# A change to a kernel

A Trainium2 kernel in raw Bass. Each change is traced through the code before it is run; then its result is given, and at the end why.

## The inputs

From the reference program:

~~~python
kernel_name = 'mk_gnn_preln_d1_gnn_r64_b75b6d'
_drawn_inputs = setup_inputs
def setup_inputs(seed: int=0):
    np.random.seed(seed)
    _w = jnp.asarray
    def _rec_inputs():
        import jax
        import jax.numpy as jnp
        _gk = jax.random.key(seed)
        x = -0.000202 + 1 * jax.random.normal(jax.random.fold_in(_gk, 1), (100000, 128), jnp.float32)
        src = jax.random.randint(jax.random.fold_in(_gk, 2), (50000,), 0, 100000, jnp.int32)
        dst = jax.random.randint(jax.random.fold_in(_gk, 3), (50000,), 0, 100000, jnp.int32)
        _o = jnp.argsort(dst, stable=True)
        src = src[_o]
        dst = dst[_o]
        edge_type_4 = jax.random.randint(jax.random.fold_in(_gk, 12), (50000,), 0, 4, jnp.int32)
        return (x, src, dst, edge_type_4)
    x, src, dst, edge_type_4 = _rec_inputs()
    def _L0_gnn_setup():
        import jax, jax.numpy as jnp
        import numpy as np
        N_NODES = 50000
        N_EDGES = 10000
        HIDDEN = 128
        EDGE_TYPES = 4
        key = jax.random.key(seed)
        ks = jax.random.split(key, 12)
        H, T = (HIDDEN, EDGE_TYPES)
        s1 = 1.0 / np.sqrt(2 * H)
        s2 = 1.0 / np.sqrt(H)
        return {'x': jax.random.normal(ks[0], (N_NODES, H), dtype=jnp.float32), 'edge_index': jax.random.randint(ks[1], (2, N_EDGES), 0, N_NODES, dtype=jnp.int64), 'edge_type': jax.random.randint(ks[2], (N_EDGES,), 0, T, dtype=jnp.int64), 'W1': jax.random.uniform(ks[3], (T, 2 * H, H), jnp.float32, -s1, s1), 'b1': jax.random.uniform(ks[4], (T, H), jnp.float32, -s1, s1), 'W2': jax.random.uniform(ks[5], (T, H, H), jnp.float32, -s2, s2), 'b2': jax.random.uniform(ks[6], (T, H), jnp.float32, -s2, s2), 'W_ih': jax.random.uniform(ks[7], (3 * H, H), jnp.float32, -s2, s2), 'W_hh': jax.random.uniform(ks[8], (3 * H, H), jnp.float32, -s2, s2), 'b_ih': jax.random.uniform(ks[9], (3 * H,), jnp.float32, -s2, s2), 'b_hh': jax.random.uniform(ks[10], (3 * H,), jnp.float32, -s2, s2)}
    _L0_gnn_all = _L0_gnn_setup()
    _L0_gnn_in = {k: v for k, v in _L0_gnn_all.items() if k in ('W1', 'b1', 'W2', 'b2', 'W_ih', 'W_hh', 'b_ih', 'b_hh')}
    del _L0_gnn_all
    return {'x': x, 'src': src, 'dst': dst, 'edge_type_4': edge_type_4, 'L0_gnn_W1': _L0_gnn_in['W1'], 'L0_gnn_b1': _L0_gnn_in['b1'], 'L0_gnn_W2': _L0_gnn_in['W2'], 'L0_gnn_b2': _L0_gnn_in['b2'], 'L0_gnn_W_ih': _L0_gnn_in['W_ih'], 'L0_gnn_W_hh': _L0_gnn_in['W_hh'], 'L0_gnn_b_ih': _L0_gnn_in['b_ih'], 'L0_gnn_b_hh': _L0_gnn_in['b_hh']}
def setup_inputs(seed=0):
    import zlib
    import numpy as np
    out = dict(_drawn_inputs(seed))
    spreads = {}
    factors = {'L0_gnn_b1': 27.024, 'L0_gnn_b2': 6.062, 'L0_gnn_b_hh': 4.909, 'L0_gnn_b_ih': 2.683}
    for name, (base, spread) in spreads.items():
        noise = np.random.default_rng([zlib.crc32(name.encode()), seed]).standard_normal(out[name].shape)
        drawn = base * np.exp(spread * noise) if base else spread * noise
        out[name] = jnp.asarray(drawn.astype(out[name].dtype))
    for name, factor in factors.items():
        out[name] = (out[name] * factor).astype(out[name].dtype)
    return out
~~~

## The kernel

This version passes the check below. Parts that the changes do not touch are left out, as marked.

~~~python
from contextlib import ExitStack
import concourse.bass as bass
from concourse import mybir
F32 = mybir.dt.float32
F32R = mybir.dt.float32r
I32 = mybir.dt.int32
ALU = mybir.AluOpType
ACT = mybir.ActivationFunctionType
AX_X = mybir.AxisListType.X
P = 128
D = 128
TYPES = 4
TILES = 4
GROUP = TILES * P
# ... lines 15 to 23 left out
TAG = 2 * D
UNROLL = 8
HEAD = 64
LAG = 20
# ... lines 28 to 34 stand in the diff
SPAN = (1 << 12) - 1
WRITE_FROM = 16
WRITE_EVERY = 4
WRITE_HEAD = 112
# ... lines 39 to 44 stand in the diff
    return not isinstance(value, int) or value > 0
def within(g, count):
    return not isinstance(g, int) or 0 <= g < count
def uses(g, slot, ring, inc):
    return (g - slot) * (inc // ring) + inc
# ... lines 50 to 57 left out
def gnn_layer(nc, x, edge_rows, dst_cols, dst_flat, types, W1, b1, W2, b2, WihT, WhhT, b_ih, b_hh, out):
    NODES = x.shape[0]
    NG = groups_of(NODES)
    EG = edge_rows.shape[1]
    ECOLS = EG * TILES
    EROWS = ECOLS * P
    SEGMENTS = -(-ECOLS // P)
# ... lines 65 to 69 left out
    WRITES = SEGMENTS * TYPES * 2 * len(PIECES)
    lists = nc.dram_tensor("lists", (JUNK + WRITES * P * LONGEST, 2), I32, kind="Internal").ap()
    DENSE = TYPES * CAP
    MROWS = DENSE + NG * GROUP
# ... lines 74 to 79 stand in the diff
            return ctx.enter_context(nc.sbuf_tensor(name, shape, dt))
        def sem(name):
            return ctx.enter_context(nc.semaphore(name))
        iota_i = sb("iota_i", [P, HALF], I32)
        iota = sb("iota", [P, HALF])
        part_i = sb("part_i", [P, 1], I32)
        part = sb("part", [P, 1])
        ident = sb("ident", [P, P])
        base_i = sb("base_i", [P, 2 * NG], I32)
# ... lines 89 to 111 left out
        list_rows = sb("list_rows", [P, SEGMENTS, len(PIECES), 2, TYPES], I32)
# ... lines 113 to 115 left out
        bound = sb("bound", [P, 4])
        rank_i = sb("rank_i", [P, 4], I32)
# ... lines 118 to 140 left out
        e_msg = sb("e_msg", [P, UNROLL, 2, 260], F32R)
        bn = sb("bn", [P, 2, LN_COLS, 3])
        half_var = sb("half_var", [P, LN_COLS])
        three_halves = sb("three_halves", [P, LN_COLS])
        root = sb("root", [P, LN_COLS])
        root2 = sb("root2", [P, LN_COLS])
        root_t = sb("root_t", [P, LN_COLS])
        root_u = sb("root_u", [P, LN_COLS])
        rstd = sb("rstd", [P, 2, LN_COLS])
# ... lines 150 to 161 left out
        n_t = sb("n_t", [P, 2, GROUP])
        n_n = sb("n_n", [P, 2, GROUP])
# ... lines 164 to 169 left out
        type_rows = borrow(n_t[:], 0, GROUP).bitcast(I32).rearrange("p (k c) -> p k c", k=TILES)
        type_rows_f = borrow(n_t[:], GROUP, GROUP).rearrange("p (k c) -> p k c", k=TILES)
        edge_cols = borrow(n_n[:], 0, 2 * ECOLS).bitcast(I32).rearrange("p (g k) -> p g k", k=2 * TILES)
        place, type_cols = (borrow(n_zc[:], at, ECOLS) for at in (0, ECOLS))
        spread_rows = borrow(n_xh[:], ECOLS, TYPES * CAP * 2 // P).bitcast(I32)
        passed = n_x[:].rearrange("p r w -> p (r w)")[:, 0:SEGMENTS * 4 * P].rearrange(
# ... lines 176 to 183 stand in the diff
        descends = borrow(n_zc[:], 0, ECOLS)
        b2_two, b2_hi, b2_lo, b2_parts = (
            e_msg[:].rearrange("p r t w -> p (r t w)")[:, at * TYPES * D:(at + 1) * TYPES * D] for at in range(4))
        b2_two, b2_parts = b2_two.bitcast(F32), b2_parts.bitcast(F32)
        ends = n_d[:].rearrange("p r w -> p (r w)").bitcast(I32).rearrange("p (k e c) -> p k e c", k=SEGMENTS, e=2)
        keys = borrow(n_out[:], 0, 2 * SEGMENTS * P).bitcast(I32).rearrange("p (k s c) -> p k s c", k=SEGMENTS, s=2)
        masks = n_sel[:].rearrange("p r k w -> p (r k w)").rearrange("p (k t c) -> p k t c", k=SEGMENTS, t=TYPES)
        pick_in = borrow(n_h[:], 0, 2 * P).rearrange("p (s c) -> p s c", s=2)
        tops, heights = (borrow(n_h[:], at * P, 2 * LONGEST).rearrange("p (s n) -> p s n", s=2) for at in (2, 3))
        forward, levels = (borrow(n_h[:], at * P, 2 * LONGEST).bitcast(I32).rearrange("p (s n) -> p s n", s=2)
                           for at in (4, 5))
        key_rise = borrow(n_h[:], 6 * P, P)
        key_level = borrow(n_h[:], 7 * P, P).bitcast(I32)
        early = e_msg[:].rearrange("p r t w -> p (r t w)")[:, UNROLL // 2 * 520:].bitcast(F32)
        picks_0 = early[:, 0:4 * P].bitcast(I32).rearrange("p (t s w) -> p t s w", t=TYPES, s=2)
        real, kind_rows = early[:, 6 * P:7 * P], early[:, 7 * P:8 * P]
        spare_i, spare = early[:, 8 * P:9 * P].bitcast(I32), early[:, 9 * P:10 * P]
        rows_work = early[:, 10 * P:11 * P]
        src_f = early[:, 11 * P:11 * P + ECOLS]
        ROW_COLS = 2 * len(PIECES) * TYPES
        spare_rows_i = spare_i[:, 0:SEGMENTS * ROW_COLS].rearrange("p (k z s t) -> p k z s t", k=SEGMENTS, z=len(PIECES), s=2)
        spare_rows = spare[:, 0:SEGMENTS * ROW_COLS].rearrange("p (k z s t) -> p k z s t", k=SEGMENTS, z=len(PIECES), s=2)
        list_base_i = spare_i[:, SEGMENTS * ROW_COLS:SEGMENTS * ROW_COLS + TYPES]
        list_base = spare[:, SEGMENTS * ROW_COLS:SEGMENTS * ROW_COLS + TYPES]
        first_row = rows_work[:, 0:TYPES]
        over = rows_work[:, TYPES:TYPES + len(PIECES) * TYPES].rearrange("p (z t) -> p z t", z=len(PIECES))
        chosen = rows_work[:, 16:16 + len(PIECES) * TYPES].rearrange("p (z t) -> p z t", z=len(PIECES))
        found_here = rows_work[:, 96:96 + TYPES]
        target = rows_work[:, 32:32 + ROW_COLS].rearrange("p (z s t) -> p z s t", z=len(PIECES), s=2)
# ... lines 213 to 215 left out
        counted = sb("counted", [P, SEGMENTS, TYPES + 1])
# ... lines 217 to 257 left out
        s_counted = sem("s_counted")
        s_based = sem("s_based")
        s_rowed = sem("s_rowed")
# ... lines 261 to 266 stand in the diff
        s_starts_two = sem("s_starts_two")
        s_odd = sem("s_odd")
        s_odd_summed = sem("s_odd_summed")
# ... lines 270 to 302 left out
        l_left = [sem(f"l_left{n}") for n in range(2)]
        l_listed = [[sem(f"l_listed{k}_{pair_}") for pair_ in range(2)] for k in range(SEGMENTS)]
# ... lines 305 to 308 left out
        ln_seeded = sem("ln_seeded")
        ln_ops = sem("ln_ops")
        ln_rooted = sem("ln_rooted")
# ... lines 312 to 314 left out
        e_normed = sem("e_normed")
# ... lines 316 to 357 left out
        def unit_rows(table, q, pair_):
            two = table[2 * pair_ * CAP:2 * (pair_ + 1) * CAP, :].rearrange("(t c) w -> c t w", t=2)
            return two[bass.ds((q - pair_) * (P // 2), P), :, :]
        def segment_of(q):
            return min(SEGMENTS - 1, -(-(q // 2 + 1 + MARGIN) // (P // TILES)) - 1)
        seg_rows = [min(P, ECOLS - k * P) for k in range(SEGMENTS)]
        @block.sync
        def _(sp):
            def load_segment(k):
                rows = slice(0, seg_rows[k])
                flat = slice(k * P * P, k * P * P + seg_rows[k] * P)
                sp.dma_start(type_rows[rows, k, :], types[0, flat].rearrange("(c p) -> c p", p=P)).then_inc(s_rows[k], 16)
                sp.dma_start(ends[rows, k, 1, :], dst_flat[flat].rearrange("(c p) -> c p", p=P)).then_inc(s_rows[k], 16)
            load_segment(0)
            sp.dma_start(edge_cols, edge_rows).then_inc(s_edges, 16)
# ... lines 373 to 378 stand in the diff
            sp.dma_start(w2[:], W2.rearrange("t p o -> p t o")).then_inc(s_weights, 16)
            sp.dma_start(wih[:], WihT).then_inc(s_weights, 16)
            sp.dma_start(whh[:], WhhT).then_inc(s_weights, 16)
# ... lines 382 to 384 left out
            sp.dma_start(b2_two[:], b2.rearrange("(a t) o -> a (t o)", a=1).to_broadcast([P, TYPES * D])
                         ).then_inc(s_weights, 16)
            def load_rows(q, m):
# ... lines 388 to 394 stand in the diff
            for n in range(2):
                sp.dma_start(pairs[:, n, :], dst_flat[n:n + EROWS].rearrange("(p c) -> p c", p=P)
                             ).then_inc(s_pairs, 16)
            def starts_and_general(i):
# ... lines 399 to 407 left out
                if i == GENERAL_STEP:
                    sp.wait_ge(s_general, 1)
                    with sp.If(sp.value_load(general[:], min_val=0, max_val=1) > 0):
# ... lines 411 to 415 left out
                        with sp.Fori(0, NODE_TILES) as n:
                            sp.dma_start(node_sums[bass.ds(n * P, P), :], g_zero).then_inc(g_cleared, 16)
                        sp.dma_start(node_sums[NG * GROUP:NG * GROUP + P, :], g_zero).then_inc(g_cleared, 16)
                        sp.wait_ge(g_scattered, 16 * ECOLS)
                        sp.dma_start(g_row_in, node_sums[0:P, :]).then_inc(g_loaded, 16)
                        with sp.Fori(0, NODE_TILES) as n:
# ... lines 422 to 425 left out
                            sp.dma_start(g_row_in, node_sums[bass.ds(n * P + P, P), :]).then_inc(g_loaded, 16)
                        sp.wait_ge(g_starts, 1)
                    sp.wait_ge(s_starts, 16)
            def step(i, m):
# ... lines 430 to 437 left out
                if isinstance(i, int) and i == LIST_HEAD - 1:
                    for k in range(segment_of(q) + 1, SEGMENTS):
                        for pair_ in range(2):
                            wait_listed(k, pair_)
# ... lines 442 to 471 left out
        def _(pool):
            G = nc.gpsimd
            G.iota(iota_i[:], pattern=[[1, HALF]], base=0, channel_multiplier=0)
            G.iota(part_i[:], pattern=[[0, 1]], base=0, channel_multiplier=1)
            G.iota(spread_rows.rearrange("p (a n k) -> p a n k", a=3, k=2), pattern=[[0, 3], [1, TYPES * CAP // P // 3], [0, 2]],
                   base=0, channel_multiplier=0).then_inc(s_spread, 1)
            G.iota(spare_i[:, 0:SEGMENTS * ROW_COLS], pattern=[[P * LONGEST, SEGMENTS * ROW_COLS]], base=JUNK,
                   channel_multiplier=LONGEST)
            G.iota(list_base_i, pattern=[[CAP, TYPES]], base=0, channel_multiplier=0)
            G.iota(base_i[:], pattern=[[HALF, 2 * NG]], base=0, channel_multiplier=0)
            G.iota(bound_i[:], pattern=[[HALF, 4]], base=0, channel_multiplier=4 * HALF)
            G.iota(limit_i[:], pattern=[[0, 16]], base=(AHEAD + 1) // 2 * P, channel_multiplier=P)
            G.iota(bound_line_i, pattern=[[HALF, 4 * P]], base=0, channel_multiplier=0)
            G.memset(three_halves[:], 1.5)
            G.memset(g_power[:], -0.5).then_inc(s_iota, 1)
            def write_half(h):
                job, side = h // 2, h % 2
# ... lines 489 to 495 stand in the diff
                                         source[:, at:at + 2 * size], None).then_inc(written, 16)
            def wait_half(h):
                job, side = h // 2, h % 2
# ... lines 499 to 505 stand in the diff
                    for t in range(2):
                        G.indirect_dma_start(e_x[:, s, 2 * end + t, :], None, x,
                                             bass.IndirectOffsetOnAxis(ap=rows_now[:, s, t, end:end + 1], axis=0)
                                             ).then_inc(e_gathered[s], 16)
            def transfers_may_start(turn):
                pool.wait_ge(l_gated, turn)
                G.tensor_tensor(gate_word[:, 0:1], g_power[0:1, 0:1], g_power[0:1, 0:1], ALU.add).then_inc(l_gated, 1)
            def general_sums():
                pool.wait_ge(s_general, 1)
                with pool.If(pool.value_load(general[:], min_val=0, max_val=1) > 0):
                    pool.wait_ge(g_cleared, 16 * (NODE_TILES + 1))
                    G.tensor_tensor(gate_word[:, 1:2], g_power[0:1, 0:1], g_power[0:1, 0:1], ALU.add).then_inc(g_gated, 1)
                    with pool.Fori(0, ECOLS) as c:
                        pool.wait_ge(g_indexed, c + 1)
                        pool.wait_ge(g_gated, 3 * c + 1)
                        G.tensor_tensor(gate_word[:, 1:2], g_power[0:1, 0:1], g_power[0:1, 0:1], ALU.add).then_inc(g_gated, 1)
                        for end in range(2):
                            G.indirect_dma_start(g_x[:, end, :], None, x,
                                                 bass.IndirectOffsetOnAxis(ap=g_idx[:, end:end + 1], axis=0)
                                                 ).then_inc(g_xed, 16)
                        G.indirect_dma_start(g_sum, None, node_sums,
                                             bass.IndirectOffsetOnAxis(ap=g_idx[:, 2:3], axis=0)).then_inc(g_fetched, 16)
                        pool.wait_ge(g_vared, c + 1)
                        G.tensor_tensor(g_rstd[:], g_var[:], g_power[:], ALU.pow).then_inc(g_rooted, 1)
                        pool.wait_ge(g_summed, c + 1)
                        pool.wait_ge(g_gated, 3 * c + 2)
                        G.tensor_tensor(gate_word[:, 1:2], g_power[0:1, 0:1], g_power[0:1, 0:1], ALU.add).then_inc(g_gated, 1)
                        G.indirect_dma_start(node_sums, bass.IndirectOffsetOnAxis(ap=g_idx[:, 2:3], axis=0),
                                             g_sum, None).then_inc(g_scattered, 16)
                        pool.wait_ge(g_scattered, 16 * c + 16)
                        pool.wait_ge(g_gated, 3 * c + 3)
                        G.tensor_tensor(gate_word[:, 1:2], g_power[0:1, 0:1], g_power[0:1, 0:1], ALU.add).then_inc(g_gated, 1)
# ... lines 538 to 546 stand in the diff
                if not within(g, NG):
                    return
                if isinstance(g, int) and g == 0:
                    pool.wait_ge(s_bases, 1)
                pool.wait_ge(n_windowed[s], uses(g, s, 4, 128))
                if due(g - 1):
                    pool.wait_ge(n_seled, g - 1)
                G.tensor_tensor(n_rel[:, s % 2, :].rearrange("p (h k) -> p h k", h=2),
                                n_win[:, s, :, TAG].bitcast(F32).rearrange("p (h k) -> p h k", h=2),
                                base[:, bass.ds(2 * g, 2)].unsqueeze(2).to_broadcast([P, 2, 2]), ALU.add).then_inc(n_reled, 1)
            def inverse_roots(i, m):
# ... lines 558 to 569 stand in the diff
                    linked(G.tensor_tensor(root_u[:], root_t[:], half_var[:], ALU.mult))
                    linked(G.tensor_tensor(root_t[:], three_halves[:], root_u[:], ALU.subtract), 1 if new is not None else 2)
                    if new is not None:
                        linked(G.tensor_tensor(new[:], root_t[:], old[:], ALU.mult))
                if due(first - 4):
                    pool.wait_ge(e_normed, first - 4)
                if due(first - LAG + 5):
                    pool.wait_ge(n_normed, first - LAG + 5)
                G.tensor_tensor(rstd[:, slot, :], root_t[:], root[:], ALU.mult).then_inc(ln_rooted, 4)
            def half_of(i):
                if not isinstance(i, int) or i < WRITE_FROM or (i - WRITE_FROM) % WRITE_EVERY:
# ... lines 581 to 583 left out
            def step(i, m):
                h = half_of(i)
                if within(i, UNITS):
                    pool.wait_ge(l_loaded[m % UNROLL], uses(i, m % UNROLL, UNROLL, 16))
                    if due(i - 7):
                        pool.wait_ge(e_normed, i - 7)
                if h is not None:
# ... lines 591 to 593 left out
                transfers_may_start(i + 1 + 2 * TYPES)
# ... lines 595 to 598 left out
                if within(i, UNITS):
                    gather(i, m, (1,))
                if h is not None:
                    write_half(h)
# ... lines 603 to 613 stand in the diff
        @block.vector
        def _(dve):
            V = nc.vector
            chain = [0]
            def link(ins):
                chain[0] += 1
                ins.then_inc(s_prep, 1)
                dve.wait_ge(s_prep, chain[0])
            def begin():
                V.memset(counted[:], 0.0)
# ... lines 624 to 640 left out
            def count_segment(k):
# ... lines 642 to 651 left out
                V.tensor_copy(counted_r[:, k, :], counted[:, k, :]).then_inc(s_counted, 1)
# ... lines 653 to 655 left out
            def key_segment(k):
# ... lines 657 to 660 left out
                link(V.tensor_scalar(key_top[rows, k:k + 1], first_f[rows, k:k + 1],
                                     float(SPAN + (KEY_ONE >> VALUE_BITS)), float(1 << VALUE_BITS), ALU.add, ALU.mult))
                link(V.tensor_scalar(key_rise[rows, :], ends[rows, k, 1, :], -float(1 << VALUE_BITS), key_top[rows, k:k + 1],
                                     ALU.mult, ALU.add))
                V.tensor_scalar(key_level[rows, :], key_rise[rows, :], float(KEY_ONE),
                                float(KEY_ONE + (SPAN << VALUE_BITS)), ALU.max, ALU.min)
# ... lines 667 to 669 left out
                link(V.tensor_tensor(keys[rows, k, 1, :], keys[rows, k, 0, :],
                                     turn_mask[rows, 1:2].to_broadcast([seg_rows[k], P]), ALU.bitwise_xor))
            def row_segment(k):
                rows = slice(0, seg_rows[k])
                n = seg_rows[k]
                dve.wait_ge(s_based, k + 1)
                link(V.scalar_tensor_tensor(out=found_here[rows, :], in0=bank[2][rows, k * TYPES:(k + 1) * TYPES],
# ... lines 677 to 686 stand in the diff
                                           in1=first_row[rows, :], op0=ALU.add, op1=ALU.add)
                link(V.tensor_copy(target[rows, :, 0, :], first_row[rows, :].unsqueeze(1).to_broadcast([n, len(PIECES), TYPES])))
                link(V.tensor_tensor(target[rows], target[rows], spare_rows[rows, k], ALU.subtract))
                link(V.tensor_tensor(target[rows], target[rows],
                                     chosen[rows].unsqueeze(2).to_broadcast([n, len(PIECES), 2, TYPES]), ALU.mult))
                V.tensor_tensor(list_rows[rows, k], target[rows], spare_rows[rows, k], ALU.add).then_inc(s_rowed, 1)
            def pick_job(job):
                k, t = job // TYPES, job % TYPES
                rows = slice(0, seg_rows[k])
                out = (picks_0[rows, t] if k == 0 else picks[rows, job - TYPES]).rearrange("p s (n e) -> p s n e", e=2)
                def after(n):
                    dve.wait_ge(s_pick, PICK_OPS * job + n)
                V.tensor_tensor(pick_in[rows], keys[rows, k].bitcast(F32),
                                masks[rows, k, t, :].bitcast(F32).unsqueeze(1).to_broadcast([seg_rows[k], 2, P]), ALU.mult
                                ).then_inc(s_pick, 1)
                after(1)
                for n in range(LONGEST // 8):
# ... lines 704 to 729 left out
                for side in range(2):
                    turned = heights[rows, side, ::-1] if side else heights[rows, side, :]
                    V.tensor_scalar(out[:, side, :, 1], turned, float(NODES - 1), 0.0, ALU.min, ALU.max).then_inc(s_pick, 1)
# ... lines 733 to 738 left out
            def type_edges():
# ... lines 740 to 746 left out
                V.tensor_copy(type_cols, bank[0][:, 0:ECOLS]).then_inc(g_type_rows, 1)
                dve.wait_ge(g_type_rows, 2)
                for t in range(TYPES):
                    V.tensor_scalar(place, type_cols, float(t), None, ALU.is_equal).then_inc(g_type_rows, 1)
                    dve.wait_ge(g_type_rows, 3 + 2 * t)
                    V.scalar_tensor_tensor(out=is_type[:, t, :], in0=dst_f[:], scalar=float(NODES), in1=place,
                                           op0=ALU.is_lt, op1=ALU.mult).then_inc(g_type_rows, 1)
                    dve.wait_ge(g_type_rows, 4 + 2 * t)
            def prepare_weights():
# ... lines 756 to 763 left out
                V.scalar_tensor_tensor(out=b2_rows[:], in0=b2_lo[:].bitcast(F32), scalar=row_is[:, 1:2],
                                       in1=b2_parts[:], op0=ALU.mult, op1=ALU.add).then_inc(s_edges_ready, 1)
                link(V.tensor_tensor(bsum[:], bih[:], bhh[:], ALU.add))
                V.tensor_scalar(bneg[:], bsum[:], -1.0, None, ALU.mult).then_inc(s_gates_ready, 1)
                V.tensor_scalar(base[:], base_i[:], -1.0, None, ALU.mult).then_inc(s_bases, 1)
            def rank_bounds():
                V.tensor_copy(bound[:], bound_i[:])
                link(V.tensor_copy(bound_line, bound_line_i))
                for k in range(SEGMENTS):
                    rows = slice(0, seg_rows[k])
                    ins = V.tensor_scalar(passed[rows, k, :], bound_line[rows, :], last_f[rows, k:k + 1], None, ALU.is_gt)
# ... lines 775 to 777 left out
                V.tensor_scalar(rank_i[:], ranked[:, :, TYPES], float(ECOLS - 1), None, ALU.min).then_inc(s_rank_i, 1)
            def list_totals():
                link(V.tensor_copy(listed[:], bank[3][:, 64:64 + SEGMENTS * TYPES].rearrange("p (k t) -> p k t", k=SEGMENTS)))
# ... lines 781 to 791 stand in the diff
                                                in1=count[:, :, t], op0=ALU.add, op1=ALU.add))
                V.tensor_copy(starts_i[:], starts_f[:].rearrange("p b t -> p (b t)")).then_inc(s_starts_i, 1)
            def check_inputs():
                dve.wait_ge(s_pairs, 32)
# ... lines 796 to 812 stand in the diff
                link(V.tensor_reduce(odd[:, 7:8], far_end[:], AX_X, ALU.add))
                totals = listed[:, SEGMENTS - 1, :]
                link(V.tensor_scalar(odd_some[:, 0:4], totals, float(WIN), None, ALU.is_lt))
                link(V.tensor_scalar(odd_some[:, 4:8], totals, float(CAP - WIN), None, ALU.is_gt))
                link(V.tensor_reduce(odd[:, 2:3], odd_some[:, 0:8], AX_X, ALU.add))
                dve.wait_ge(s_starts_two, 32)
                link(V.tensor_tensor(odd_some[0:BP, :], starts_two[:, 1, :], starts_two[:, 0, :], ALU.subtract))
                link(V.tensor_scalar(odd_some[0:BP, :], odd_some[0:BP, :], float(WIN), None, ALU.is_gt))
                link(V.tensor_reduce(odd[0:BP, 3:4], odd_some[0:BP, :], AX_X, ALU.add))
                link(V.tensor_scalar(limit[:], limit_i[:], float(CAP), float(-WIN), ALU.min, ALU.add))
                limits = limit[:].rearrange("p (b t) -> p b t", t=TYPES)
                late = odd_some[:].rearrange("p (b t) -> p b t", t=TYPES)
                for t in range(TYPES):
                    ins = V.scalar_tensor_tensor(out=late[0:BP, :, t], in0=limits[0:BP, :, t], scalar=float(t * CAP),
                                                 in1=starts_f[0:BP, :, t], op0=ALU.add, op1=ALU.is_lt)
# ... lines 828 to 831 left out
                V.tensor_scalar(general[:], bank[BT[0]][0:1, 0:1], 0.5, None, ALU.is_gt).then_inc(s_general, 1)
            def general_sums():
                dve.wait_ge(s_general, 1)
                with dve.If(dve.value_load(general[:], min_val=0, max_val=1) > 0):
                    type_edges()
                    V.memset(g_zero, 0.0).then_inc(g_blank, 1)
                    with dve.Fori(0, ECOLS) as c:
# ... lines 839 to 842 left out
                        V.tensor_copy(g_idx[:, 2:3], dst_i[:, bass.ds(c, 1)]).then_inc(g_indexed, 1)
# ... lines 844 to 848 left out
                        V.tensor_scalar(g_spread, ones128[:], g_dst[:], None, ALU.mult).then_inc(g_spreaded, 1)
# ... lines 850 to 854 left out
                        V.scalar_tensor_tensor(out=g_shift[:], in0=g_mv[:, :, 0], scalar=-1.0, in1=g_rstd[:],
                                               op0=ALU.mult, op1=ALU.mult).then_inc(g_ops, 1)
# ... lines 857 to 870 left out
                        V.tensor_scalar(g_msg, bank[2][:, 0:D], g_types[:, 0:1], None, ALU.mult).then_inc(g_messaged, 1)
# ... lines 872 to 887 left out
                    with dve.Fori(0, NODE_TILES) as n:
# ... lines 889 to 892 left out
                        V.tensor_scalar(g_tag[:], g_tag[:], float(P), None, ALU.add).then_inc(g_blank, 1)
                        dve.wait_ge(g_blank, 2 * n + 4)
                        V.tensor_tensor(g_row_out[:, D:2 * D].bitcast(F32R), g_row_in, g_row_out[:, 0:D],
                                        ALU.subtract).then_inc(g_split, 1)
# ... lines 897 to 910 left out
            def node_stats(g, m, batch_m):
                s, r, slot = m % UNROLL, batch_m % 4, batch_m % UNROLL // 4
                tail = isinstance(g, int) and g == NG - 1
                dve.wait_ge(n_loaded[s], uses(g, s, UNROLL, 16) + (16 * (len(parts) - 1) if tail else 0))
                for k in range(0, TILES, 2):
                    last = tile_pair_stats(slot, 8 * r + 4 + k,
                                           n_x[:, s, k * D:(k + 2) * D].rearrange("p (t d) -> p t d", t=2))
                return last
            def ln_part(i, m, place):
                third = m % 4
                first = i - third - 4
                if third == 3 or not within(first, LN_END):
                    return
                slot = (m - third - 4) % UNROLL // 4
                if (third, place) == (0, 5):
                    dve.wait_ge(n_stats, min(i, LN_LAST) if isinstance(i, int) else i)
                    if due(first):
                        dve.wait_ge(ln_rooted, first)
                    V.tensor_scalar(half_var[:], bn[:, slot, :, 2], 0.5 / D, 0.5 * EPS, ALU.mult, ALU.add
                                    ).then_inc(ln_vared, 4)
                elif (third, place) == (0, 7):
# ... lines 932 to 937 stand in the diff
                                           op0=ALU.mult, op1=ALU.mult).then_inc(ln_shifted, 4)
            def step(i, m):
                g, s = i - LAG - 2, (m - LAG - 2) % 4
                if within(g, NG):
                    dve.wait_ge(n_back, g + 1)
                    if due(g - 3):
                        dve.wait_ge(n_stored[s], uses(g - 4, s, 4, 16))
                    V.tensor_tensor(n_out[:, s, :], n_xh[:, s, :], bank[BHN][:], ALU.subtract).then_inc(n_outed, 1)
                q, s = i - 10, (m - 10) % UNROLL
                if within(q, UNITS):
                    dve.wait_ge(e_high, q + 1)
                    V.tensor_tensor(e_msg[:, s, :, D:2 * D],
                                    bank[BE1][:, message_part].rearrange("p (t d) -> p t d", t=2),
                                    e_msg[:, s, :, 0:D].bitcast(F32), ALU.subtract).then_inc(e_low, 1)
# ... lines 952 to 965 left out
                if within(g, NG):
# ... lines 967 to 970 left out
                    V.scalar_tensor_tensor(out=bank[BIN][:], in0=bank[BHN][:], scalar=bhh[:, 2:3], in1=n_r[:, s, :],
                                           op0=ALU.add, op1=ALU.mult).then_inc(n_ted, 1)
# ... lines 973 to 978 left out
                if within(g, NG):
                    dve.wait_ge(n_hhi, g + 1)
                    V.tensor_tensor(n_h_lo[:, s % 2, :], bank[BT[s % 2]][:], n_h_hi[:, s % 2, :].bitcast(F32),
                                    ALU.subtract).then_inc(n_hlo, 1)
                ln_part(i, m, 4)
                if within(g, NG):
                    dve.wait_ge(n_ahi, g + 1)
                    V.tensor_tensor(n_a_lo[:, s % 2, :], bank[BA][:], n_a_hi[:, s % 2, :].bitcast(F32),
                                    ALU.subtract).then_inc(n_alo, 1)
# ... lines 988 to 998 left out
                if within(g, NG):
                    dve.wait_ge(n_ned, g + 1)
                    V.tensor_tensor(n_d[:, s, :], bank[BT[s]][:], n_n[:, s, :], ALU.subtract).then_inc(n_ded, 1)
                ln_part(i, m, 6)
                if within(g, NG):
# ... lines 1004 to 1007 left out
                    V.tensor_tensor(n_e[:, s, :], n_d[:, s, :], n_zc[:, s, :], ALU.mult).then_inc(n_eed, 1)
# ... lines 1009 to 1040 left out
        def _(act):
# ... lines 1042 to 1049 left out
            def normalise_edges(i, m, tiles):
# ... lines 1051 to 1053 left out
                slot, col = wait_norm(i, m)
# ... lines 1055 to 1059 left out
                if 3 in tiles:
                    last.then_inc(e_normed, 1)
            def normalise_nodes(i, m, tiles):
# ... lines 1063 to 1065 left out
                slot, col = wait_norm(i, m)
# ... lines 1067 to 1110 left out
            def step(i, m):
# ... lines 1112 to 1139 left out
                if within(q, UNITS):
# ... lines 1141 to 1143 left out
                    for t in range(2):
                        cols = slice(t * P, (t + 1) * P)
                        kind = 2 * ((m - 9) % 2) + t
# ... lines 1147 to 1150 left out
                if within(g, NG):
# ... lines 1152 to 1154 left out
                    A.activation(n_n[:, s, :], bank[BIN][:], ACT.Tanh, bias=bih[:, 2:3]).then_inc(n_ned, 1)
# ... lines 1156 to 1171 left out
        def _(pe):
# ... lines 1173 to 1240 left out
            def step(i, m):
# ... lines 1242 to 1254 left out
                if within(q, UNITS):
                    pe.wait_ge(e_normed, q + 1)
# ... lines 1257 to 1281 left out
                if within(q, UNITS):
# ... lines 1283 to 1285 left out
                    for t in range(2):
                        o = bank[BE1][:, t * P:(t + 1) * P]
                        kind = 2 * ((m - 9) % 2) + t
# ... lines 1289 to 1298 left out
                if within(q, UNITS):
                    pe.wait_ge(e_relued, q + 1)
                    first = 2 * ((m - 9) % 2)
# ... lines 1302 to 1324 left out
def kernel(**inputs):
# ... lines 1326 to 1328 left out
    src, dst, types = (np.asarray(inputs[n]) for n in ("src", "dst", "edge_type_4"))
# ... lines 1330 to 1358 left out
~~~

## The check

Each version is built for the chip and then run in the instruction-level simulator with its race detector on. The run must end, and the outputs must be finite and agree with the reference within bounds. A version can fail by a data race, a semaphore race, a deadlock, NaN or inf, wrong values, a read of memory that it has not written, or a refusal by the build. The simulator fills memory that was never written with NaN and refuses most reads of bytes that still belong to an earlier tile.

## Change 1, to the kernel above

~~~diff
--- before.py
+++ after.py
@@ -28,7 +28,9 @@
 AHEAD = 7
 MARGIN = 5
 PIECES = (32, 16, 8)
+FIRST_PIECES = (26, 13)
 LONGEST = PIECES[0]
+FIRST_HALVES = (0, 2, 1, 4, 3, 6, 5, 7)
 VALUE_BITS = 17
 KEY_ONE = 1 << 29
 PICK_OPS = 22
@@ -39,6 +41,11 @@
 LIST_HEAD = 128
 LN_COLS = 32
 LN_ROOTS = 12
+VECTOR_ROOTS = 16
+def pieces_of(k):
+    return FIRST_PIECES if k == 0 else PIECES
+def left_writes(job):
+    return sum(len(pieces_of(n // TYPES)) for n in range(job % 2, job + 1, 2))
 def groups_of(rows):
     return -(-rows // GROUP)
 def due(value):
@@ -74,6 +81,7 @@
     messages = nc.dram_tensor("messages", (MROWS, PITCH), F32, kind="Internal").ap()
     node_sums = nc.dram_tensor("node_sums", (NG * GROUP + P, D), F32, kind="Internal").ap()
     starts_dram = nc.dram_tensor("starts", (P * 16,), I32, kind="Internal").ap()
+    ends_types = nc.dram_tensor("ends_types", (ECOLS, 2, P), I32, kind="Internal").ap()
     ctx = ExitStack()
     with ctx:
         def sb(name, shape, dt=F32):
@@ -176,8 +184,8 @@
             "p (k b) -> p k b", k=SEGMENTS)
         bound_line_i = borrow(n_x[:], SEGMENTS * 4 * P, 4 * P).bitcast(I32)
         bound_line = borrow(n_x[:], (SEGMENTS + 1) * 4 * P, 4 * P)
-        found = n_t[:].rearrange("p r w -> p (r w)").bitcast(I32).rearrange("p (k b c) -> p k b c", k=2, b=4)
-        found_f = n_n[:].rearrange("p r w -> p (r w)").rearrange("p (k b c) -> p k b c", k=2, b=4)
+        found = n_t[:].rearrange("p r w -> p (r w)").bitcast(I32).rearrange("p (b k c) -> p b k c", b=4, k=2)
+        found_f = n_n[:].rearrange("p r w -> p (r w)").rearrange("p (b k c) -> p b k c", b=4, k=2)
         smaller = borrow(n_zc[:], 0, 4 * P).rearrange("p (b c) -> p b c", b=4)
         mine = borrow(n_zc[:], 4 * P, 4 * P).rearrange("p (b c) -> p b c", b=4)
         pairs = borrow(n_r[:], 0, 2 * ECOLS).bitcast(I32).rearrange("p (k c) -> p k c", k=2)
@@ -261,6 +269,7 @@
         s_pick = sem("s_pick")
         s_rank_i = sem("s_rank_i")
         s_found = sem("s_found")
+        s_table = sem("s_table")
         s_starts_i = sem("s_starts_i")
         s_starts_out = sem("s_starts_out")
         s_starts = sem("s_starts")
@@ -373,6 +382,8 @@
             for k in range(1, SEGMENTS):
                 load_segment(k)
             sp.dma_start(dst_i[:], dst_cols).then_inc(s_dst, 16)
+            sp.dma_start(ends_types[:, 0, :], dst_flat[0:EROWS].rearrange("(c p) -> c p", p=P)).then_inc(s_table, 16)
+            sp.dma_start(ends_types[:, 1, :], types[0, :].rearrange("(c p) -> c p", p=P)).then_inc(s_table, 16)
             sp.wait_ge(s_spread, 1)
             sp.dma_start(lists[0:TYPES * CAP, :].rearrange("(p c) k -> p (c k)", p=P), spread_rows).then_inc(s_padded, 16)
             sp.dma_start(w1[:], W1.rearrange("t (k p) o -> p t k o", p=P)).then_inc(s_weights, 16)
@@ -388,7 +399,7 @@
                 s = m % UNROLL
                 sp.dma_start(rows_now[:, s], unit_rows(lists, q, m % 2)).then_inc(l_loaded[s], 16)
             def wait_listed(k, pair_):
-                sp.wait_ge(l_listed[k][pair_], 2 * len(PIECES) * 16)
+                sp.wait_ge(l_listed[k][pair_], 2 * len(pieces_of(k)) * 16)
             for q in range(2):
                 wait_listed(0, q)
                 load_rows(q, q)
@@ -489,7 +500,7 @@
                 k, t = job // TYPES, job % TYPES
                 rows = slice(0, seg_rows[k])
                 source = (picks_0[rows, t, side, :] if k == 0 else picks[rows, job - TYPES, side, :])
-                for z, size in enumerate(PIECES):
+                for z, size in enumerate(pieces_of(k)):
                     at = 2 * (LONGEST - size) if side else 0
                     written = l_listed[k][t // 2] if side else l_left[job % 2]
                     G.indirect_dma_start(lists, bass.IndirectOffsetOnAxis(ap=list_rows[rows, k, z, side, t:t + 1], axis=0),
@@ -499,7 +510,7 @@
                 pool.wait_ge(s_pick, PICK_OPS * (job + 1))
                 pool.wait_ge(s_rowed, 1 if job < TYPES else SEGMENTS)
                 if side:
-                    pool.wait_ge(l_left[job % 2], (job // 2 + 1) * len(PIECES) * 16)
+                    pool.wait_ge(l_left[job % 2], left_writes(job) * 16)
             def gather(q, m, ends_):
                 s = m % UNROLL
                 for end in ends_:
@@ -538,9 +549,9 @@
             pool.wait_ge(s_iota, 1)
             G.tensor_tensor(gate_word[:, 0:1], g_power[0:1, 0:1], g_power[0:1, 0:1], ALU.add).then_inc(l_gated, 1)
             pool.wait_ge(s_padded, 16)
-            for h in range(2 * TYPES):
+            for turn, h in enumerate(FIRST_HALVES):
                 wait_half(h)
-                transfers_may_start(h + 1)
+                transfers_may_start(turn + 1)
                 write_half(h)
             def relative_tags(g, m):
                 s = m % 4
@@ -558,12 +569,14 @@
                 first = i - 5
                 if m % 4 != 1 or not within(first, LN_END):
                     return
+                if isinstance(first, int) and first < VECTOR_ROOTS:
+                    return
                 slot = (m - 5) % UNROLL // 4
                 made = [0]
                 def linked(ins, count=1):
                     made[0] += count
                     ins.then_inc(ln_ops, count)
-                    pool.wait_ge(ln_ops, first * (LN_ROOTS // 4) + made[0])
+                    pool.wait_ge(ln_ops, (first - VECTOR_ROOTS) * (LN_ROOTS // 4) + made[0])
                 pool.wait_ge(ln_seeded, first + 4)
                 for old, new in ((root, root2), (root2, root), (root, None)):
                     linked(G.tensor_tensor(root_t[:], old[:], old[:], ALU.mult))
@@ -603,11 +616,11 @@
                 inverse_roots(i, m)
                 if isinstance(i, int) and i == 3:
                     pool.wait_ge(s_rank_i, 1)
+                    pool.wait_ge(s_table, 32)
                     for b in range(4):
-                        for k, table in enumerate((dst_flat[0:EROWS], types[0, :])):
-                            G.indirect_dma_start(found[:, k, b, :], None, table.rearrange("(c p) -> c p", p=P),
-                                                 bass.IndirectOffsetOnAxis(ap=rank_i[:, b:b + 1], axis=0)
-                                                 ).then_inc(s_found, 16)
+                        G.indirect_dma_start(found[:, b].rearrange("p k c -> p (k c)"), None,
+                                             ends_types.rearrange("c k p -> c (k p)"),
+                                             bass.IndirectOffsetOnAxis(ap=rank_i[:, b:b + 1], axis=0)).then_inc(s_found, 16)
                 if isinstance(i, int) and i == GENERAL_STEP:
                     general_sums()
             pipeline(nc, pool, LAST, LOOP_END, step, WRITE_HEAD)
@@ -677,10 +690,10 @@
                                             scalar=float(max(P * (k * P // TILES - MARGIN), 0)),
                                             in1=counted[rows, k, 0:TYPES], op0=ALU.is_ge, op1=ALU.mult))
                 V.tensor_tensor(first_row[rows, :], bank[2][rows, k * TYPES:(k + 1) * TYPES], list_base[rows, :], ALU.add)
-                for z, size in enumerate(PIECES):
+                for z, size in enumerate(pieces_of(k)):
                     ins = V.tensor_scalar(over[rows, z, :], found_here[rows, :], float(size), None, ALU.is_ge)
                 link(ins)
-                for z, size in enumerate(PIECES):
+                for z, size in enumerate(pieces_of(k)):
                     V.scalar_tensor_tensor(out=chosen[rows, z, :], in0=found_here[rows, :], scalar=float(2 * size),
                                            in1=over[rows, z, :], op0=ALU.is_le if z == 0 else ALU.is_lt, op1=ALU.mult)
                     V.scalar_tensor_tensor(out=target[rows, z, 1, :], in0=found_here[rows, :], scalar=-float(size),
@@ -781,11 +794,11 @@
                 for k in range(1, SEGMENTS):
                     link(V.tensor_tensor(listed[:, k, :], listed[:, k, :], listed[:, k - 1, :], ALU.add))
             def find_starts():
-                dve.wait_ge(s_found, 16 * 8)
+                dve.wait_ge(s_found, 16 * 4)
                 link(V.tensor_copy(found_f, found))
-                link(V.tensor_tensor(smaller, found_f[:, 0], bound[:].unsqueeze(2).to_broadcast([P, 4, P]), ALU.is_lt))
+                link(V.tensor_tensor(smaller, found_f[:, :, 0], bound[:].unsqueeze(2).to_broadcast([P, 4, P]), ALU.is_lt))
                 for t in range(TYPES):
-                    link(V.scalar_tensor_tensor(out=mine, in0=found_f[:, 1], scalar=float(t), in1=smaller,
+                    link(V.scalar_tensor_tensor(out=mine, in0=found_f[:, :, 1], scalar=float(t), in1=smaller,
                                                 op0=ALU.is_equal, op1=ALU.mult))
                     link(V.tensor_reduce(count[:, :, t:t + 1].rearrange("p b a -> p (b a)"), mine, AX_X, ALU.add))
                     link(V.scalar_tensor_tensor(out=starts_f[:, :, t], in0=ranked[:, :, t], scalar=float(t * CAP),
@@ -796,17 +809,19 @@
                 link(V.tensor_tensor(descends, pairs[:, 0, :], pairs[:, 1, :], ALU.is_gt))
                 V.tensor_reduce(odd[:, 0:1], descends, AX_X, ALU.add)
                 list_totals()
-                counts = counted[:, :, 0:TYPES]
                 sizes = sized[:].rearrange("p (k t) -> p k t", k=SEGMENTS)
                 for k in range(SEGMENTS - 1):
                     link(V.tensor_scalar(short[:, k, :], listed[:, SEGMENTS - 1, :],
                                          float(P * ((k + 1) * P // TILES - MARGIN)), None, ALU.min))
                 link(V.tensor_tensor(short[:], listed[:, 0:SEGMENTS - 1, :], short[:], ALU.is_lt))
                 V.tensor_reduce(odd[:, 1:2], short[:].rearrange("p k t -> p (k t)"), AX_X, ALU.add)
-                link(V.tensor_scalar(sizes, counts, float(2 * LONGEST), None, ALU.is_gt))
+                V.tensor_scalar(sizes[:, 0, :], counted[:, 0, 0:TYPES], float(2 * FIRST_PIECES[0]), None, ALU.is_gt)
+                link(V.tensor_scalar(sizes[:, 1:, :], counted[:, 1:, 0:TYPES], float(2 * LONGEST), None, ALU.is_gt))
                 link(V.tensor_reduce(odd[:, 5:6], sized[:], AX_X, ALU.add))
-                link(V.scalar_tensor_tensor(out=sizes, in0=counts, scalar=float(PIECES[-1]), in1=counts,
-                                            op0=ALU.is_lt, op1=ALU.mult))
+                V.scalar_tensor_tensor(out=sizes[:, 0, :], in0=counted[:, 0, 0:TYPES], scalar=float(FIRST_PIECES[-1]),
+                                       in1=counted[:, 0, 0:TYPES], op0=ALU.is_lt, op1=ALU.mult)
+                link(V.scalar_tensor_tensor(out=sizes[:, 1:, :], in0=counted[:, 1:, 0:TYPES], scalar=float(PIECES[-1]),
+                                            in1=counted[:, 1:, 0:TYPES], op0=ALU.is_lt, op1=ALU.mult))
                 link(V.tensor_reduce(odd[:, 6:7], sized[:], AX_X, ALU.add))
                 link(V.tensor_tensor(far_end[:], last_f[:], first_f[:], ALU.subtract))
                 link(V.tensor_scalar(far_end[:], far_end[:], float(SPAN), None, ALU.is_gt))
@@ -932,6 +947,17 @@
                     dve.wait_ge(ln_vared, first + 4)
                     V.tensor_scalar(root[:].bitcast(I32), half_var[:].bitcast(I32), -0.5, float(RSQRT_SEED - (1 << 22)),
                                     ALU.mult, ALU.add).then_inc(ln_seeded, 4)
+                    if isinstance(first, int) and first < VECTOR_ROOTS:
+                        dve.wait_ge(ln_seeded, first + 4)
+                        for old, new in ((root, root2), (root2, root), (root, None)):
+                            link(V.tensor_tensor(root_t[:], old[:], old[:], ALU.mult))
+                            link(V.tensor_tensor(root_u[:], root_t[:], half_var[:], ALU.mult))
+                            link(V.tensor_scalar(root_t[:], root_u[:], -1.0, 1.5, ALU.mult, ALU.add))
+                            if new is not None:
+                                link(V.tensor_tensor(new[:], root_t[:], old[:], ALU.mult))
+                        if due(first - 4):
+                            dve.wait_ge(e_normed, first - 4)
+                        V.tensor_tensor(rstd[:, slot, :], root_t[:], root[:], ALU.mult).then_inc(ln_rooted, 4)
                 elif (third, place) == (2, 3):
                     dve.wait_ge(ln_rooted, first + 4)
                     V.scalar_tensor_tensor(out=shift[:, slot, :], in0=bn[:, slot, :, 1], scalar=-1.0, in1=rstd[:, slot, :],
~~~

### Trace

1. Hunks in order.
   - Constants: `FIRST_PIECES = (26, 13)`, `FIRST_HALVES`, `VECTOR_ROOTS = 16`, and the helpers `pieces_of` and `left_writes`.
   - DRAM tensor `ends_types` (ECOLS, 2, 128).
   - `found`/`found_f` are reordered to b, k, c.
   - Semaphore `s_table`.
   - Two DRAM-to-DRAM copies on SP increment it.
   - `wait_listed` counts by `pieces_of(k)`.
   - `write_half` loops over `pieces_of(k)`, and `wait_half` uses `left_writes`.
   - The first eight halves go in a new order.
   - Pool's inverse roots skip `first < 16`, with `ln_ops` rebased.
   - Four indirect gathers replace eight.
   - `row_segment` loops over `pieces_of(k)`.
   - `find_starts` waits for 64 and reindexes.
   - `check_inputs` splits segment 0 from the others.
   - `ln_part` computes the roots on DVE for `first < 16`.

2. Sizes. For 50000 edges in groups of 512, EG = 98 and ECOLS = 392. SEGMENTS = 4, and `seg_rows` = 128, 128, 128, 8. Segment 0 has no padding.

3. Do pieces 26 and 13 cover the counts? A count n is written from the left and from the right with one size. The range is 26..52 for z=0 (`is_ge` 26, `is_le` 52) and 13..25 for z=1 (`is_lt` 26). Counts per row and type are near 32 with deviation near 4.9, so both limits lie about four deviations out. A nonzero count beyond them sets `odd` and takes the general path, since the new checks use `2 * FIRST_PIECES[0]` and `FIRST_PIECES[-1]`. The source slices are 0:52 or 12:64 for size 26, and 0:26 or 38:64 for 13, inside 64 columns.

4. Order of halves 0,2,1,4,3,6,5,7. Each side-1 half must follow its left half.
   - h=1 waits `l_left[0]` ≥ 32. Only job 0 has added by then, two pieces × 16.
   - h=3 waits `l_left[1]` ≥ 32, and job 3's left (h=6) is issued later.
   - h=5 waits `l_left[0]` ≥ 64 after jobs 0 and 2.
   - h=7 waits `l_left[1]` ≥ 64.
   - Job 4 gives 2+2+3 = 7, a wait at 112.

   Each wait asks for every increment issued so far, so no other increment can meet it early. Gate turns remain 1..8. The `s_pick` wait of h=2 needs only picks of job 1, which go to their own `picks_0[rows, t]`.

5. `l_listed[0][pair]` gets two types × two pieces × 16 = 64, and `wait_listed` asks for 2·2·16 = 64. For k ≥ 1 it stays 96. These agree.

6. The table. Who writes `ends_types` before the gathers? SP's two copies each add 16, and Pool waits `s_table` ≥ 32, which is the full count of both. The DMA page says the full increment means the data has landed. The gather takes row `rank_i` of 256 words into `found[:, b]`, also 256 contiguous words. Rank is capped at ECOLS-1 = 391. Four gathers give 64, matching `16 * 4`. `found_f[:, :, 0]` is [P, 4, 128], the shape of `smaller`, and `found_f[:, :, 1]` fits `mine`. The bytes borrowed from `n_t` and `n_n` are the same 1024 words.

7. DVE roots, first = 0, 4, 8, 12, at steps i = 4, 8, 12, 16 in the static head. `ln_part` waits on `ln_seeded`. It then links the eleven operations, each with its own wait, since by the DRAIN warning the DRAIN does not make a same-engine read-after-write safe. The last product reads `root_t` and `root`, both already waited for. Slot reuse: at first=8 the wait is `e_normed` ≥ 4, and at first=12 it is ≥ 8. The missing `n_normed` wait concerns first-15, which is negative, so it was never due. Does the wait at DVE step 12 deadlock? Units 0..3 need the shift of first=0, issued at DVE step 6. At step 16, units 4..7 need the shift from step 10. The printed stages consume nothing later, though ACT's wait lines are left out.

8. Hand-over at first=16. DVE waits `ln_rooted` ≥ 16 before rewriting `half_var`, then seeds, and Pool waits `ln_seeded` ≥ 20. So `root_t`, `root_u` and `ln_rooted` change engine in order. Pool's `ln_ops` starts from (16-16)·3 = 0 and adds 12 per batch: ten ones and a two. The count closes.

9. `check_inputs`: the segment 0 write and the segments 1..3 write touch disjoint cells. The second is linked, and the DVE queue is strict FIFO. Rows 8..127 of segment 3 hold the zeros of `V.memset(counted[:], 0.0)`, which yield 0 in both tests.

10. `row_segment(0)`: which cells are now written? `chosen` is [P, 3, 4] at columns 16..27 of `rows_work`. `target` is [P, 3, 2, 4] at 32..55. For k=0 the loop runs z = 0, 1. So `chosen[rows, 0:2]` and `target[rows, 0:2, 1, :]` are written. The copy into `target[rows, :, 0, :]` still uses `len(PIECES)` = 3 and covers side 0 of z=2. Left unwritten are `chosen[rows, 2, :]` (columns 24..27) and `target[rows, 2, 1, :]` (columns 52..55). `over[rows, 2, :]` is unwritten too, but nothing reads it for k=0.

11. Are these cells read? `V.tensor_tensor(target[rows], target[rows], spare_rows[rows, k], ALU.subtract)` reads all 24 columns of `target`, including 52..55. The next product reads `chosen[rows].unsqueeze(2)` over all three z, including 24..27. The last add writes the result to `list_rows[rows, 0]` as int32. Segment 0 is the first segment, so segments 1..3 have not filled the cells. Their loops would be the first to write z=2.

12. Could another name have filled them? `rows_work` is `early[:, 10 * P:11 * P]`, flat `e_msg` columns 3360..3487. The `b2_*` views end at 2048. `picks_0`, `real`, `kind_rows`, `spare` and `src_f` are other ranges of `early`. `e_msg` rows are 260 wide, and the tag of row 12 falls at 3376, which is `rows_work` 16, not 24..27 or 52..55. Messages reach `e_msg` only in the pipeline, after lists exist. Part of `begin` is left out, so a memset there cannot be excluded; no printed line shows one.

13. Does the garbage reach an output? `write_half` for k=0 no longer issues z=2, so `list_rows[:, 0, 2]` is never used as an address. The final values would be right. The fault is the read itself: NaN-filled, never-written SBUF enters two arithmetic operations, which the check names as a failure.

14. Weighing. Halves, counts, table and root hand-over close. What remains is certain on every schedule: `row_segment(0)` reads z=2 cells of `target` and `chosen` that its shortened loop no longer writes. It comes early in preparation, ahead of any gather. The forecast is a refused read of unwritten memory. The same event could be reported as NaN on the way, and a pass is possible if a left-out line fills the region or the simulator tolerates the unused result.

Verdict before the run: it reads memory that it has not written, or goes out of bounds (chance of passing: 33 in 100).

### Result

The version read memory that it had not written, or went out of bounds.

~~~text
RuntimeError: Attempt to read data for sbuf tensor e_msg (id: 64) accessed memory that's partially uninitialized
~~~

## Trying a fix

Steps 10 and 11 found it: `e_msg` in the message backs `rows_work`, whose columns 52..55 the subtraction reads unwritten for segment 0; `chosen` columns 24..27 follow. A repair must bound all four following operations by `pieces_of(k)`, since `write_half` never uses the third address.

~~~diff
--- before.py
+++ after.py
@@ -699,9 +699,11 @@
                     V.scalar_tensor_tensor(out=target[rows, z, 1, :], in0=found_here[rows, :], scalar=-float(size),
                                            in1=first_row[rows, :], op0=ALU.add, op1=ALU.add)
-                link(V.tensor_copy(target[rows, :, 0, :], first_row[rows, :].unsqueeze(1).to_broadcast([n, len(PIECES), TYPES])))
-                link(V.tensor_tensor(target[rows], target[rows], spare_rows[rows, k], ALU.subtract))
-                link(V.tensor_tensor(target[rows], target[rows],
-                                     chosen[rows].unsqueeze(2).to_broadcast([n, len(PIECES), 2, TYPES]), ALU.mult))
-                V.tensor_tensor(list_rows[rows, k], target[rows], spare_rows[rows, k], ALU.add).then_inc(s_rowed, 1)
+                made = len(pieces_of(k))
+                link(V.tensor_copy(target[rows, 0:made, 0, :], first_row[rows, :].unsqueeze(1).to_broadcast([n, made, TYPES])))
+                link(V.tensor_tensor(target[rows, 0:made], target[rows, 0:made], spare_rows[rows, k, 0:made], ALU.subtract))
+                link(V.tensor_tensor(target[rows, 0:made], target[rows, 0:made],
+                                     chosen[rows, 0:made].unsqueeze(2).to_broadcast([n, made, 2, TYPES]), ALU.mult))
+                V.tensor_tensor(list_rows[rows, k, 0:made], target[rows, 0:made], spare_rows[rows, k, 0:made],
+                                ALU.add).then_inc(s_rowed, 1)
             def pick_job(job):
                 k, t = job // TYPES, job % TYPES
~~~

For segment 0 every operation now covers z = 0 and 1, the cells its loop writes; later segments keep all three. No semaphore count changes, and the unwritten third entry of `list_rows` has no printed reader. The read came early, so it may have hidden a fault in the table gathers or in the roots moved to the vector engine. The trace found those closed, apart from waits in left-out lines, so a pass is the likelier end. Chance of passing: 80 in 100.

The patched version passed the check.

The run confirms that the read is gone, and no later fault showed; the patch was not run on a chip. It removes the refused read itself and gives up nothing of the change; by the printed code no address that `write_half` uses differs.

"A repair must bound all four" is too strong: the copy reads only `first_row`, so bounding the subtract, multiply and add would do. Filling the third entries, as before the change, would do too. `write_half` skips the third address for k = 0 only.

## Why change 1 failed

The deciding rule is the check's own: a vector engine instruction's read of SBUF that the version has not written fails, whether or not its result is used. Before the change the loop ran over `PIECES`, so each segment wrote all its entries first.

On a chip the stale cells could only reach `list_rows[:, 0, 2]`, which `write_half` no longer uses for k=0. By the code only the checker objects (not run on a chip).

The trace in hindsight. The forecast was right, and for the right cause: steps 10 and 11 decided it. Recounted, and holding: `rows_work` starts at 2080 + 1280 = 3360, the wait for job 4 is 7 × 16 = 112, and the roots are eleven linked operations and a last product on either engine.

Step 12 left open a memset in the left-out part of `begin`; the message names only `e_msg`, but the pass of a patch that bounds only these operations settles that the region was not fully filled. Step 7 left ACT's wait lines open. The patched version keeps the hand-over of the roots and passed, so that doubt closes for the simulator only. Step 14's hedge about a tolerated unused result is settled too: the checker refuses the read itself.

To carry over. When a loop that fills slices of a scratch buffer is shortened for one case, check every later whole-buffer operation on it, even where the extra results are never used. Count which columns the first pass writes against those each later instruction reads.
